# A change to a kernel

A Trainium2 kernel in raw Bass. Each change is traced through the code before it is run; then its result is given, and at the end why.

## The inputs

From the reference program:

~~~python
kernel_name = 'mk_decoder_preln_d2_seqx_r4_218c71'
~~~

The reference program's inputs, by name, type and shape:

~~~text
x: float32 [16, 256, 256]
ctx_1024: float32 [16, 256, 256]
fside_Bx1xSxS2_0: float32 [16, 1, 256, 256]
L0_attn_Wq: float32 [16, 256, 64]
L0_attn_Wk: float32 [16, 256, 64]
L0_attn_Wv: float32 [16, 256, 64]
L0_attn_Wo: float32 [16, 64, 256]
L0_attn_bq: float32 [16, 64]
L0_attn_bk: float32 [16, 64]
L0_attn_bv: float32 [16, 64]
L0_attn_bo: float32 [256]
L0_xattn_Wq: float32 [1024, 256]
L0_xattn_Wk: float32 [1024, 256]
L0_xattn_Wv: float32 [1024, 256]
L0_xattn_Wo: float32 [256, 1024]
L0_ffn_norm_weight: float32 [256]
L0_ffn_gate_w: float32 [8, 256]
L0_ffn_w1: float32 [8, 512, 256]
L0_ffn_b1: float32 [8, 512]
L0_ffn_w2: float32 [8, 256, 512]
L0_ffn_b2: float32 [8, 256]
L1_attn_w_qkv: float32 [768, 256]
L1_attn_w_out: float32 [256, 256]
L1_xattn_Wq: float32 [256, 256]
L1_xattn_bq: float32 [256]
L1_xattn_Wk: float32 [256, 256]
L1_xattn_bk: float32 [256]
L1_xattn_Wv: float32 [256, 256]
L1_xattn_bv: float32 [256]
L1_ffn_w_q: float32 [256, 512]
L1_ffn_w_k: float32 [256, 512]
L1_ffn_w_gate: float32 [256, 64]
L1_ffn_value_experts: float32 [8, 8, 256, 64]
L1_ffn_output_experts: float32 [8, 8, 64, 256]
~~~

## The kernel

This version passes the check below. Parts that the changes do not touch are left out, as marked.

~~~python
from contextlib import ExitStack
import concourse.bass as bass
from concourse import mybir
ALU = mybir.AluOpType
ACT = mybir.ActivationFunctionType
F32 = mybir.dt.float32
F32R = mybir.dt.float32r
U32 = mybir.dt.uint32
X = mybir.AxisListType.X
P = 128
D = 256
DC = D // P
S = 256
ST = S // P
B = 16
TILES = B * ST
X_PARTS = 8
MEASURED = TILES // X_PARTS
# ... lines 19 to 39 left out
    at = back % steps
# ... lines 41 to 43 left out
        if n < 0 or n >= B * steps:
            return None
        return n, at, b - over
    return b * steps + back, at, (b - over if over else b)
# ... lines 48 to 56 stand in the diff
    def whole(self, n):
        _, _, place, src = self.list[n]
        return self.stage[:, n, 0:src.shape[1]] if n < self.STAGES else place
    def load(self, eng, first, last):
        for n in range(first, min(last, len(self.list))):
            if n >= self.WINDOW:
                eng.wait_ge(self.split, n - self.WINDOW + 1)
            eng.dma_start(self.whole(n), self.list[n][3]).then_inc(self.moved[n % self.WINDOW], 16)
    def all_split(self, eng):
        eng.wait_ge(self.split, len(self.list))
    def load_rest(self, eng):
        self.load(eng, self.STAGES, len(self.list))
        self.all_split(eng)
    def round(self, nc, act, first, last):
# ... lines 71 to 76 stand in the diff
            nc.vector.tensor_tensor(self.list[n][1], self.whole(n), self.list[n][0].bitcast(F32),
                                    ALU.subtract).then_inc(self.split, 1)
def product3(nc, out, stationary, moving, start, stop, **kw):
    (sh, sl), (mh, ml) = stationary, moving
# ... lines 81 to 86 left out
def constants(nc, c, pieces, load_first):
    with nc.semaphore("s_zero") as filled, nc.semaphore("s_const") as const_ready, \
            nc.semaphore("s_stats") as stats, nc.sbuf_tensor("bn_first", [P, MEASURED, 6], F32) as bn_all, \
            nc.sbuf_tensor("spare_first", [P, 1], F32) as spare, nc.Block() as block:
        c.spent += [filled, const_ready, stats]
        @block.gpsimd
        def _(pool):
# ... lines 94 to 100 left out
            nc.gpsimd.affine_select(out=c.ident[:], in_=c.ident[:], compare_op=ALU.not_equal, fill=1.0,
                                    base=0, pattern=[[-1, P]], channel_multiplier=1).then_inc(const_ready, 1)
            for mask, fill in ((c.causal, NEG_L0), (c.causal_min, NEG_MIN)):
                nc.gpsimd.affine_select(out=mask[:, P:], in_=mask[:, P:], compare_op=ALU.is_ge, fill=fill,
                                        base=0, pattern=[[-1, P]], channel_multiplier=1).then_inc(const_ready, 1)
            ready = 3
            for mask, width in ((c.half, 64), (c.head16, 16), (c.head16k, 16)):
                n = P // width
                nc.gpsimd.affine_select(out=mask[:], in_=mask[:], compare_op=ALU.is_ge, fill=0.0, base=0,
                                        pattern=[[-width, n]], channel_multiplier=1).then_inc(const_ready, 1)
                ready += 1
                pool.wait_ge(const_ready, ready)
                nc.gpsimd.affine_select(out=mask[:], in_=mask[:], compare_op=ALU.is_ge, fill=0.0, base=width - 1,
                                        pattern=[[width, n]], channel_multiplier=-1).then_inc(const_ready, 1)
# ... lines 115 to 128 left out
        def _(dve):
            nc.vector.memset(c.eps[:], LN_EPS).then_inc(c.begun, 1)
            for n in range(MEASURED):
                if n % (TILES // X_PARTS) == 0:
                    dve.wait_ge(c.x_in[n // (TILES // X_PARTS)], 16)
# ... lines 134 to 140 left out
def batch_stats(nc, dve, c, stats, b, bn=None, mv2=None):
# ... lines 142 to 147 left out
        last = nc.vector.bn_stats(bn[:, i, :], c.x[:, bass.ds(b * ST + i, 1), :].rearrange("p a d -> p (a d)"))
# ... lines 149 to 152 left out
        last = nc.vector.bn_aggr(mv2[:, i, :], bn[:, i, :])
    last.then_inc(stats, 1)
    dve.wait_ge(stats, 3 * b + 2)
    nc.vector.tensor_scalar(c.mv[:, bass.ds(b * ST, ST), :].rearrange("p a d -> p (a d)"),
                            mv2[:].rearrange("p a d -> p (a d)"), 1.0, None, ALU.mult).then_inc(stats, 1)
def attention(nc, c, tag, pieces, w, load_next, cross=False, causal=False, bias=None, bo=None):
# ... lines 159 to 163 left out
    with ExitStack() as ctx:
        sb = lambda name, shape, dt=F32: ctx.enter_context(nc.sbuf_tensor(f"{tag}_{name}", shape, dt))
        ps = lambda name: ctx.enter_context(nc.psum_tensor(f"{tag}_{name}", [P, 512], F32))
        def sem(name):
            c.spent.append(ctx.enter_context(nc.semaphore(f"{tag}_{name}")))
            return c.spent[-1]
# ... lines 170 to 230 left out
        def _(sp):
            def context(b):
# ... lines 233 to 235 left out
                sp.dma_start(ctx_stage[:], c.dram["ctxT"][:, bass.ds(b, 1), :, :].rearrange("p a c s -> p (a c) s")).then_inc(ctx_in, 16)
                sp.dma_start(mask_stage[:], c.dram["mask"][:, bass.ds(b, 1), :, :].rearrange("p a c s -> p (a c) s")).then_inc(mask_in, 16)
# ... lines 238 to 249 left out
        def _(pe):
# ... lines 251 to 260 left out
            def project(g, s, b):
# ... lines 262 to 265 left out
                if not late(b, 1):
                    pe.wait_ge(pieces.split, s + 1)
# ... lines 268 to 350 left out
        def _(dve):
# ... lines 352 to 397 left out
            def rest_k(g, s):
                dve.wait_ge(v_ready, g + 1)
                nc.vector.tensor_tensor(kT[1][:, s % 2, :], ps_kv[:, 0:S], kT[0][:, s % 2, :].bitcast(F32),
                                        ALU.subtract).then_inc(k_ready, 1)
            def row_max(g, s, j):
# ... lines 403 to 406 left out
                for i in range(ST):
                    n = (i + 1) * P if causal else S
                    add = c.causal[:, (ST - 1 - i) * P:(ST - 1 - i) * P + n] if causal else mask[:, i, :]
# ... lines 410 to 424 left out
            def rest_z(g, s):
# ... lines 426 to 428 left out
                if bias is not None:
                    nc.vector.scalar_tensor_tensor(zT[1][:, s % 2, :], z, bias["v"][:, s:s + 1], high,
                                                   ALU.add, ALU.subtract).then_inc(zT_ready, 1)
                else:
                    nc.vector.tensor_tensor(zT[1][:, s % 2, :], z, high, ALU.subtract).then_inc(zT_ready, 1)
            def rest_inputs(b):
                flat = lambda t: t[:].rearrange("p c s -> p (c s)")
                dve.wait_ge(xnT_round, b + 1)
                nc.vector.tensor_tensor(flat(xnT[1]), ps_q[:], flat(xnT[0]).bitcast(F32), ALU.subtract).then_inc(xnT_ready, 1)
                if isinstance(b, int) and b == 0 and not cross:
                    pieces.rest(nc, dve, 1, AHEAD)
                if cross:
                    dve.wait_ge(ctx_round, b + 1)
                    nc.vector.tensor_tensor(flat(ctxT[1]), flat(ctx_stage), flat(ctxT[0]).bitcast(F32),
                                            ALU.subtract).then_inc(ctx_ready, 1)
                    if isinstance(b, int) and b == 0:
                        pieces.rest(nc, dve, 1, AHEAD)
            def add_to_x(b):
                dve.wait_ge(projected, PAIRS * b + PAIRS)
                xb = c.x[:, bass.ds(b * ST, ST), :].rearrange("p a d -> p (a d)")
                nc.vector.tensor_tensor(xb, xb, ps_out[:], ALU.add).then_inc(out_read, 1)
            def add_bias(b):
                dve.wait_ge(out_read, b + 1)
                for i in range(ST):
                    xt = c.x[:, bass.ds(b * ST + i, 1), :].rearrange("p a d -> p (a d)")
# ... lines 454 to 503 left out
        def _(act):
            nc.scalar.activation(rstd[:, 0:known], c.mv[:, 0:known, 1:2].rearrange("p a d -> p (a d)"), ACT.Sqrt,
                                 bias=c.eps[:]).then_inc(rstd_s, 1)
            def take_rest():
                act.wait_ge(measured, TILES - MEASURED + 1)
# ... lines 509 to 589 left out
            steps(act, slot)
def routed_experts(nc, c, tag, pieces, w1, w2, gate_w, b1, b2, norm_w, load_next):
    E, HID, FC, TOPS = 8, 512, 4, 2
    NT = -(-(TOPS * TILES + E - 1) // 4) * 4
# ... lines 594 to 599 stand in the diff
        sem = lambda name: c.kept.enter_context(nc.semaphore(f"{tag}_{name}"))
        rstd = sb("rstd", [P, TILES])
        ms = sb("ms", [P, TILES])
        grow = sb("grow", [P, TILES])
        move = sb("move", [P, TILES])
# ... lines 605 to 614 stand in the diff
        top = sb("top", [P, TOPS, TILES], F32, choosing)
        pick = sb("pick", [P, TILES], F32, choosing)
        diff = sb("diff", [P, TILES], F32, choosing)
        ex = sb("ex", [P, TILES], F32, choosing)
        ones_f = eq[:, 0:P // E, :].rearrange("p n e -> p (n e)")
        tri_f = eq[:, P // E:2 * P // E, :].rearrange("p n e -> p (n e)")
# ... lines 621 to 634 stand in the diff
        choosing.close()
        working = ExitStack()
        rows = sb("rows", [P, RR, D], F32, working)
        xT = [sb(f"xT{n}", [P, 2, DC, P], F32R, working) for n in range(2)]
# ... lines 639 to 641 left out
        y = sb("y", [P, RY, D], F32, working)
        working.close()
        ps_x = [ps("ps_x0"), ps("ps_x1")]
        ps_h = [ps("ps_h0"), ps("ps_h1")]
# ... lines 646 to 654 stand in the diff
        tT_ready = sem("tT_ready")
        gated = sem("gated")
        lT_ready = sem("lT_ready")
        l_ps = sem("l_ps")
        made = sem("made")
        made_pool = sem("made_pool")
# ... lines 661 to 668 stand in the diff
        x_ready = sem("x_ready")
        h_ps = sem("h_ps")
        raw_ready = sem("raw_ready")
        ht_ps = sem("ht_ps")
        gelu_done = sem("gelu_done")
        h_round = sem("h_round")
        hT_ready = sem("hT_ready")
# ... lines 676 to 682 stand in the diff
        def all_stored(eng):
            for k in range(RY):
                eng.wait_ge(y_out[k], 16 * len(range(k, NT, RY)))
        def owners(eng):
            eng.wait_ge(made, CHOICES)
            regs = [eng.alloc_register(f"{tag}_owner{n}") for n in range(WORDS)]
            eng.load(regs, owner[0:1, :])
            words = [eng.snap(r, min_val=0, max_val=16 ** PER - 1) for r in regs]
            return regs, lambda n: ((words[n // PER] >> (4 * (n % PER))) & 7).with_bounds(min_val=0, max_val=E - 1)
# ... lines 692 to 724 stand in the diff
            nc.gpsimd.memset(run[1][:, 0:Q // 2, :], 0.0).then_inc(made_pool, 1)
# ... lines 726 to 748 stand in the diff
                nc.gpsimd.tensor_copy(hT[0][:, n % 2], h[:, n % 2]).then_inc(h_round, 1)
        @block.tensor
        def _(pe):
            c.wait_weights(pe, tag)
            def turn_t(b):
                pe.wait_ge(t_ready, b + 1)
# ... lines 755 to 761 left out
            def gates(b):
                pe.wait_ge(tT_ready, b + 1)
                if b == 0:
                    pe.wait_ge(pieces.split, 1)
# ... lines 766 to 782 left out
                if b >= 2:
                    turn_gates(b - 2)
            pe.wait_ge(const_round, 2)
# ... lines 786 to 791 stand in the diff
                pe.wait_ge(rows_in[n % RR], 16 * (n // RR + 1))
                if n >= 2:
                    pe.wait_ge(x_ready, n - 1)
                for dc in range(DC):
                    last = nc.tensor.transpose(ps_x[n % 2][:, dc * P:(dc + 1) * P], rows[:, n % RR, dc * P:(dc + 1) * P], c.ident[:])
                last.then_inc(xT_ps, 1)
            def first(n):
# ... lines 799 to 835 left out
        def _(dve):
# ... lines 837 to 839 left out
            nc.vector.tensor_tensor(ms[:], rstd[:], rstd[:], ALU.mult).then_inc(root, 1)
            dve.wait_ge(root, 4)
            nc.vector.tensor_tensor(ms[:], ms[:], c.mv[:, :, 1:2].rearrange("p a d -> p (a d)"), ALU.mult).then_inc(root, 1)
# ... lines 843 to 845 left out
            nc.vector.tensor_tensor(ms[:], ms[:], rstd[:], ALU.mult).then_inc(root, 1)
            dve.wait_ge(root, 8)
            def normal(n):
                return nc.vector.tensor_scalar(t[:, n % RT, :], xt(n), mean(n), ms[:, n:n + 1], ALU.subtract, ALU.mult)
# ... lines 850 to 855 stand in the diff
            def rest_tT(b):
                dve.wait_ge(tT_round, b + 1)
                for dc in range(DC):
                    last = nc.vector.scalar_tensor_tensor(tT[1][:, b % 2, dc, :], ps_x[b % 2][:, dc * S:(dc + 1) * S], norm_w[:, dc:dc + 1],
                                                          tT[0][:, b % 2, dc, :].bitcast(F32), ALU.mult, ALU.subtract)
# ... lines 861 to 870 left out
            def done(ins):
                nonlocal k
                k += 1
                ins.then_inc(made, 1)
# ... lines 875 to 887 stand in the diff
            best(0)
            done(nc.vector.scalar_tensor_tensor(logits[:], one[:, 0].bitcast(F32), NEG_MIN, logits[:], ALU.mult, ALU.add))
            best(1)
            done(nc.vector.tensor_tensor(diff[:], top[:, 1, :], top[:, 0, :], ALU.subtract))
            dve.wait_ge(counted, 2)
            span = lambda n, shift: flat(run[n][:, Q // 2 - shift:Q // 2 - shift + Q, :])
# ... lines 894 to 901 left out
            done(nc.vector.tensor_reduce(ends[0][:, 4:4 + E], full, X, ALU.add))
            done(nc.vector.tensor_scalar(first_row[:], ends[0][:, 4:4 + E], -1.0, None, ALU.mult))
            shift, side = 1, 0
            while shift < E:
                done(nc.vector.tensor_tensor(ends[1 - side][:, 4:4 + E], ends[side][:, 4:4 + E],
# ... lines 907 to 917 stand in the diff
            done(nc.vector.tensor_tensor(flat(at), span(src, 0), ps_tot[:], ALU.subtract))
            done(nc.vector.tensor_tensor(flat(at), flat(at), ps_pre[:], ALU.add))
# ... lines 920 to 925 stand in the diff
            done(nc.vector.reciprocal(wt[:, 0, :], wt[:, 0, :]))
            done(nc.vector.tensor_tensor(wt[:, 1, :], wt[:, 0, :], ex[:], ALU.mult))
# ... lines 928 to 940 stand in the diff
                for dc in range(DC):
                    last = nc.vector.scalar_tensor_tensor(xT[1][:, n % 2, dc, :], ps_x[n % 2][:, dc * P:(dc + 1) * P], norm_w[:, dc:dc + 1],
                                                          xT[0][:, n % 2, dc, :].bitcast(F32), ALU.mult, ALU.subtract)
# ... lines 944 to 949 left out
            def rest_h(n):
                dve.wait_ge(h_round, n + 1)
                nc.vector.tensor_tensor(hT[1][:, n % 2], h[:, n % 2], hT[0][:, n % 2].bitcast(F32), ALU.subtract).then_inc(hT_ready, 1)
            def take_y(n):
# ... lines 954 to 956 left out
                nc.vector.tensor_tensor(y[:, n % RY, :], ps_y[n % 2][:, 0:D],
                                        b2[:, bass.ds(owner_of(n) * D, D)], ALU.add).then_inc(y_ready, 1)
            rest_x(0)
            for n in range(NT + 3):
                if n >= 3:
                    take_y(n - 3)
                if 2 <= n < NT + 2:
                    rest_h(n - 2)
                if n + 1 < NT:
# ... lines 966 to 971 stand in the diff
        def _(act):
            nc.scalar.activation(rstd[:], c.mv[:, :, 1:2].rearrange("p a d -> p (a d)"), ACT.Sqrt, bias=c.eps[:]).then_inc(root, 1)
            act.wait_ge(root, 5)
# ... lines 975 to 982 left out
            for b in range(B):
                act.wait_ge(tT_ps, b + 1)
                if b >= 2:
                    act.wait_ge(gated, b - 1)
                for dc in range(DC):
                    last = nc.scalar.mul(tT[0][:, b % 2, dc, :], ps_x[b % 2][:, dc * S:(dc + 1) * S], norm_w[:, dc:dc + 1])
# ... lines 989 to 1001 stand in the diff
                if n >= 2:
                    act.wait_ge(h_ps, n - 1)
                for dc in range(DC):
# ... lines 1005 to 1023 left out
def small_heads(nc, c, tag, w_qk, w_v, load_next, softmax, bq=None, bk=None, bv=None, w_out=None):
    TOPS = 2
# ... lines 1026 to 1032 left out
    with ExitStack() as ctx:
        sb = lambda name, shape: ctx.enter_context(nc.sbuf_tensor(f"{tag}_{name}", shape, F32))
        ps = lambda name: ctx.enter_context(nc.psum_tensor(f"{tag}_{name}", [P, 512], F32))
        def sem(name):
            s = ctx.enter_context(nc.semaphore(f"{tag}_{name}"))
            if not softmax:
                c.spent_l1.append(s)
            return s
# ... lines 1041 to 1045 left out
        split = sb("split", [P, 2, S])
# ... lines 1047 to 1113 left out
        def _(sp):
            if not softmax:
                load_next(sp)
            else:
                def batch(b):
                    if late(b, 1):
                        sp.wait_ge(ctx_ready, b)
                    sp.dma_start(ctx_stage[:], c.dram["ctxT"][:, bass.ds(b, 1), :, :].rearrange("p a c s -> p (a c) s")).then_inc(ctx_in, 16)
                def store_x(b):
                    sp.wait_ge(added, STEPS * b + STEPS)
                    sp.dma_start(c.mid[bass.ds(b, 1)].rearrange("b p i d -> p (b i) d"),
                                 c.x[:, bass.ds(b * ST, ST), :]).then_inc(c.mid_out, 16)
# ... lines 1126 to 1134 left out
        if not softmax:
            @block.gpsimd
            def _(pool):
                def make_keep():
                    nc.gpsimd.memset(keep[:], 1.0).then_inc(keep_made, 1)
                    pool.wait_ge(keep_made, 1)
                    for blk in (0, 2):
                        nc.gpsimd.affine_select(out=keep[:, blk * P:(blk + 1) * P], in_=keep[:, blk * P:(blk + 1) * P],
                                                compare_op=ALU.is_ge, fill=0.0, base=0, pattern=[[1, P]],
                                                channel_multiplier=-1).then_inc(keep_made, 1)
# ... lines 1145 to 1152 left out
                def add_experts(b):
                    for i in range(ST):
                        n = b * ST + i
                        xt = c.x[:, n, :]
                        pool.wait_ge(gathered[i], 16 * TOPS * (b + 1))
                        for r in range(TOPS):
                            nc.gpsimd.tensor_scalar(fetched[:, i, r, :], fetched[:, i, r, :], c.wt[:, r, n:n + 1], None,
                                                    ALU.mult).then_inc(weighted, 1)
                        pool.wait_ge(weighted, TOPS * (n - ST) + 1)
                        nc.gpsimd.tensor_tensor(xt, xt, fetched[:, i, 0, :], ALU.add).then_inc(half_sum, 1)
                        pool.wait_ge(weighted, TOPS * (n - ST) + 2)
                        pool.wait_ge(half_sum, n + 1)
                        nc.gpsimd.tensor_tensor(xt, xt, fetched[:, i, 1, :], ALU.add).then_inc(summed, 1)
# ... lines 1166 to 1170 left out
        else:
            @block.gpsimd
            def _(pool):
# ... lines 1174 to 1181 left out
                def apart(g, s, b):
# ... lines 1183 to 1186 left out
                    nc.gpsimd.tensor_scalar(split[:, s % 2, :], qk[:, s // 2, 0, :], c.half16[:, s % 2:s % 2 + 1], None,
                                            ALU.mult).then_inc(split_ready, 1)
# ... lines 1189 to 1209 left out
        def _(pe):
# ... lines 1211 to 1241 left out
            def scores(g, s):
# ... lines 1243 to 1249 left out
                for i in range(ST):
                    for j in range(J):
                        rows = slice(32 * j, 32 * j + 32)
# ... lines 1253 to 1336 left out
        def _(dve):
# ... lines 1338 to 1346 left out
            def add_first():
                for i in range(ST):
                    xt = c.x[:, i, :]
# ... lines 1350 to 1578 left out
def gated_heads(nc, c, tag, pieces, w_qk, qk_halves, w_gate, w_val, w_out, load_own):
    STEPS, E, HEADS, LAST, OUT_LAG = 4, 8, 8, 5, 4
# ... lines 1581 to 1584 left out
    with ExitStack() as ctx:
        sb = lambda name, shape, dt=F32: ctx.enter_context(nc.sbuf_tensor(f"{tag}_{name}", shape, dt))
        ps = lambda name: ctx.enter_context(nc.psum_tensor(f"{tag}_{name}", [P, 512], F32))
        sem = lambda name: ctx.enter_context(nc.semaphore(f"{tag}_{name}"))
# ... lines 1589 to 1594 left out
        rev = sb("rev", [P, ST * HEADS, E])
        gate = sb("gate", [P, ST * HEADS, E])
        eq = sb("eq", [P, ST * HEADS, E])
# ... lines 1598 to 1631 left out
        made = sem("made")
# ... lines 1633 to 1694 left out
        def _(pool):
            pool.wait_ge(xn_ready, 1)
            nc.gpsimd.iota(rev[:], pattern=[[0, ST * HEADS], [-1, E]], base=E, channel_multiplier=0,
                           allow_small_or_imprecise_dtypes=True).then_inc(revved, 1)
# ... lines 1699 to 1701 left out
            nc.gpsimd.affine_select(out=sel, in_=sel, compare_op=ALU.not_equal, fill=1.0, base=0,
                                    pattern=[[-1, E], [-E, 2], [0, 64]], channel_multiplier=1).then_inc(made, 1)
# ... lines 1704 to 1708 left out
        def _(pe):
# ... lines 1710 to 1728 left out
            def project(g, s, b):
# ... lines 1730 to 1737 left out
                for w in range(2):
                    for dc in range(DC):
                        at, first, end = ps_qk[:, w * S:(w + 1) * S], dc == 0, dc == DC - 1
# ... lines 1741 to 1758 left out
            def scores(g, s, batches):
# ... lines 1760 to 1762 left out
                for i in range(ST):
                    for j in range(2):
                        rows = slice(64 * j, 64 * j + 64)
# ... lines 1766 to 1850 left out
        def _(dve):
# ... lines 1852 to 1867 left out
                def done(ins):
                    nonlocal k
                    k += 1
                    ins.then_inc(pick_s, 1)
                    dve.wait_ge(pick_s, PICKS * b + k)
# ... lines 1873 to 1914 left out
            def row_max(g, s, j):
# ... lines 1916 to 1919 left out
                for i in range(ST):
                    n = (i + 1) * P
                    add = c.causal_min[:, (ST - 1 - i) * P:(ST - 1 - i) * P + n]
# ... lines 1923 to 1953 left out
            def slot(b, s):
# ... lines 1955 to 1985 left out
                if not late(b, WHOLE) and b == WHOLE - 1 and s >= 2:
                    for n in range(2 * s - 4, 2 * s - 2):
                        dve.wait_ge(qk_round, n + 1)
                        nc.vector.tensor_tensor(qk_rest[:, n], w_qk[:, n], qk_rounded[:, n].bitcast(F32),
                                                ALU.subtract).then_inc(qk_split, 1)
# ... lines 1991 to 1994 left out
            dve.wait_ge(made, MADE)
# ... lines 1996 to 1998 left out
        def _(act):
# ... lines 2000 to 2045 left out
            def slot(b, s):
# ... lines 2047 to 2065 left out
                if not late(b, WHOLE) and b == WHOLE - 1 and s >= 2:
                    act.wait_ge(pieces.split, len(pieces.list))
# ... lines 2068 to 2072 left out
            act.wait_ge(made, MADE)
            run_steps(act, STEPS, slot, LAST)
def layouts(v):
# ... lines 2076 to 2083 left out
    def rows(w):
        return w.reshape(-1, P, w.shape[-1]).transpose(1, 0, 2)
    x = v["x"].reshape(TILES, P, D).transpose(1, 0, 2)
    ctx = v["ctx_1024"].reshape(B, S, DC, P).transpose(3, 0, 2, 1)
# ... lines 2088 to 2113 left out
def program(nc, dram, mid, slots, y, out):
    c = Core()
    c.mid = mid
    c.slots = slots
# ... lines 2118 to 2122 left out
    with ExitStack() as ctx:
        c.kept = ctx
        sb = lambda name, shape: ctx.enter_context(nc.sbuf_tensor(name, shape, F32))
        sem = lambda name: ctx.enter_context(nc.semaphore(name))
# ... lines 2127 to 2131 left out
        c.waited = sem("waited")
# ... lines 2133 to 2142 left out
        c.slot_at = ctx.enter_context(nc.sbuf_tensor("slot_at", [P, 2, TILES], U32))
        c.x_in = [sem(f"x_in{q}") for q in range(X_PARTS)]
        loads = {}
        def load(eng, tag, dst, src):
            eng.dma_start(dst, src).then_inc(loads[tag][0], 16)
            loads[tag][1] += 16
        for tag in ("a0", "c0", "f0", "l1", "c1", "f1"):
            loads[tag] = [sem(f"w_{tag}"), 0]
        c.wait_weights = lambda eng, tag: eng.wait_ge(loads[tag][0], loads[tag][1])
# ... lines 2152 to 2162 left out
        def halves(ctx, name, shape):
            rounded = ctx.enter_context(nc.sbuf_tensor(f"{name}_rounded", [P, *shape], F32R))
            arriving = ExitStack()
            whole = arriving.enter_context(nc.sbuf_tensor(f"{name}_whole", [P, *shape], F32))
            arriving.close()
            return [rounded, ctx.enter_context(nc.sbuf_tensor(f"{name}_rest", [P, *shape], F32R)), whole]
        staging = ExitStack()
        small = staging.enter_context(nc.sbuf_tensor("small", [P, Pieces.STAGES * PIECE], F32))
        staging.close()
        qk_rounded = ctx.enter_context(nc.sbuf_tensor("f1_qk_rounded", [P, 4, 2, DC, P], F32R))
# ... lines 2173 to 2179 stand in the diff
        pieces["c0"].list += [(None, None, None, dram["c0_w"][:, n]) for n in range(Pieces.STAGES)]
        def load_c0(sp):
            pieces["c0"].load(sp, 0, Pieces.STAGES)
        with ExitStack() as room:
            c.causal = room.enter_context(nc.sbuf_tensor("causal", [P, 2 * P], F32))
            w = halves(room, "a0_w", [8, 4 * D])
            attention_pieces("a0", w)
            a0, load_a0 = weights(room, "a0", bq=[8], bk=[8], bv=[8], bo=[D])
# ... lines 2188 to 2194 left out
        flat = lambda ap: ap.rearrange("p a b m -> p (a b m)") if len(ap.shape) == 4 else ap.rearrange("p a m -> p (a m)")
# ... lines 2196 to 2200 left out
        f0, load_f0_small = weights(room_f0, "f0", norm=[DC], b1=[32], b2=[8 * D])
# ... lines 2202 to 2235 left out
        whole = ExitStack()
# ... lines 2237 to 2247 left out
def kernel(**inputs):
# ... lines 2249 to 2251 left out
    nc = bacc.Bacc("TRN2", target_bir_lowering=False, num_devices=1)
    arrays, dram = {}, {}
    for name, a in layouts({k: np.asarray(v) for k, v in inputs.items()}).items():
        arrays[f"in_{name}"] = a
        dram[name] = nc.dram_tensor(f"in_{name}", a.shape, mybir.dt.from_np(a.dtype), kind="ExternalInput").ap()
    out = nc.dram_tensor("out_x", (P, TILES, D), F32, kind="ExternalOutput").ap()
    mid = nc.dram_tensor("x_mid", (B, P, ST, D), F32, kind="Internal").ap()
    slots = nc.dram_tensor("f0_slot_rows", (72, P, D), F32, kind="Internal").ap()
    y = nc.dram_tensor("f0_slot_out", (72, P, D), F32, kind="Internal").ap()
    program(nc, dram, mid, slots, y, out)
    r = run_bass_kernel_spmd(nc, [arrays], core_ids=[0])
    return r.results[0]["out_x"].transpose(1, 0, 2).reshape(B, S, D)
~~~

## The check

Each version is built for the chip and then run in the instruction-level simulator with its race detector on. The run must end, and the outputs must be finite and agree with the reference within bounds. A version can fail by a data race, a semaphore race, a deadlock, NaN or inf, wrong values, a read of memory that it has not written, or a refusal by the build. The simulator fills memory that was never written with NaN and refuses most reads of bytes that still belong to an earlier tile.

## Change 1, to the kernel above

~~~diff
--- before.py
+++ after.py
@@ -48,9 +48,8 @@
 PIECE = 1024
 class Pieces:
     STAGES = 2
-    WINDOW = 4
-    def __init__(self, nc, ctx, tag, stage, list):
-        self.stage, self.list = stage, list
+    def __init__(self, nc, ctx, tag, stage, list, window=4):
+        self.stage, self.list, self.WINDOW = stage, list, window
         self.moved = [ctx.enter_context(nc.semaphore(f"{tag}_moved{n}")) for n in range(self.WINDOW)]
         self.rounded = ctx.enter_context(nc.semaphore(f"{tag}_rounded"))
         self.split = ctx.enter_context(nc.semaphore(f"{tag}_split"))
@@ -71,6 +70,11 @@
         for n in range(first, min(last, len(self.list))):
             act.wait_ge(self.moved[n % self.WINDOW], 16 * (n // self.WINDOW + 1))
             nc.scalar.copy(self.list[n][0], self.whole(n)).then_inc(self.rounded, 1)
+    def rest_by_pool(self, nc, pool, first, last):
+        for n in range(first, min(last, len(self.list))):
+            pool.wait_ge(self.rounded, n + 1)
+            nc.gpsimd.tensor_tensor(self.list[n][1], self.whole(n), self.list[n][0].bitcast(F32),
+                                    ALU.subtract).then_inc(self.split, 1)
     def rest(self, nc, dve, first, last):
         for n in range(first, min(last, len(self.list))):
             dve.wait_ge(self.rounded, n + 1)
@@ -594,6 +598,7 @@
     WORDS, PER = NT // 4, 4
     Q = TOPS * TILES
     RT, RR, RY = 4, 4, 3
+    GROUP = 8
     with ExitStack() as ctx:
         sb = lambda name, shape, dt=F32, room=ctx: room.enter_context(nc.sbuf_tensor(f"{tag}_{name}", shape, dt))
         ps = lambda name: ctx.enter_context(nc.psum_tensor(f"{tag}_{name}", [P, 512], F32))
@@ -605,10 +610,20 @@
         rms_eps = sb("rms_eps", [P, 1])
         wt, slot_at = c.wt, c.slot_at
         owner = sb("owner", [P, WORDS], U32)
+        ids = sb("ids", [P, NT], U32)
         choosing = ExitStack()
-        t = sb("t", [P, RT, D], F32, choosing)
-        tT = [sb(f"tT{n}", [P, 2, DC, S], F32R, choosing) for n in range(2)]
-        rev = sb("rev", [P, TILES, E], F32, choosing)
+        gating = ExitStack()
+        t = sb("t", [P, RT, D], F32, gating)
+        tT = [sb(f"tT{n}", [P, 2, DC, S], F32R, gating) for n in range(2)]
+        gating.close()
+        hot_row = sb("hot_row", [P, 2, GROUP, P], F32, choosing)
+        hot_tile = sb("hot_tile", [P, 2, GROUP, NT], F32, choosing)
+        rev = sb("rev", [P, E], F32, choosing)
+        row_no = sb("row_no", [P, P], F32, choosing)
+        block_no = sb("block_no", [P, NT], F32, choosing)
+        token_no = sb("token_no", [P, TILES], F32, choosing)
+        tile_of = sb("tile_of", [P, Q], F32, choosing)
+        row_of = sb("row_of", [P, Q], F32, choosing)
         logits = sb("logits", [P, TILES, E], F32, choosing)
         eq = sb("eq", [P, TILES, E], F32, choosing)
         one = sb("one", [P, TOPS, TILES, E], F32R, choosing)
@@ -621,14 +636,13 @@
         ones = sb("ones", [P, P], F32R, choosing)
         tri = sb("tri", [P, P], F32R, choosing)
         run = [sb(f"run{n}", [P, Q // 2 + Q, E], F32, choosing) for n in range(2)]
-        zeros = run[0][:, 0:Q // 2, :].rearrange("p n e -> p (n e)")
         step128 = sb("step128", [P, TILES], F32, choosing)
         full = logits[:].rearrange("p n e -> p (n e)").rearrange("p (e k) -> p e k", e=E)
         ends = [sb(f"ends{n}", [P, 4 + E], F32, choosing) for n in range(2)]
         first_row = sb("first_row", [P, E], F32, choosing)
         slot_f = sb("slot_f", [P, Q], F32, choosing)
-        tile_no = sb("tile_no", [P, NT, E - 1], F32, choosing)
-        owner_f = sb("owner_f", [P, NT], F32, choosing)
+        tile_no = hot_row[:, 1].rearrange("p g m -> p (g m)")[:, 0:NT * (E - 1)].rearrange("p (n e) -> p n e", e=E - 1)
+        owner_f = hot_tile[:, 1, 0, :]
         power = sb("power", [P, WORDS, PER], F32, choosing)
         word_f = sb("word_f", [P, WORDS], F32, choosing)
         lT = run[1][0:E, Q // 2:Q // 2 + 2 * S // E, :].rearrange("p n e -> p (n e)").rearrange("p (k s) -> p k s", k=2)
@@ -646,9 +660,13 @@
         ps_t = [ps("ps_t0"), ps("ps_t1")]
         ps_y = [ps("ps_y0"), ps("ps_y1")]
         ps_l, ps_pre, ps_tot = ps_y[0], ps_t[0], ps_t[1]
+        ps_ids = ps_y[1][:, 0:NT]
         root = sem("root")
         zeroed = sem("zeroed")
-        cleared = sem("cleared")
+        t_out = [sem(f"t_out{n}") for n in range(2)]
+        tile_hot = sem("tile_hot")
+        hot_ready = sem("hot_ready")
+        placed = sem("placed")
         t_ready = sem("t_ready")
         tT_ps = sem("tT_ps")
         tT_round = sem("tT_round")
@@ -661,8 +679,6 @@
         const_round = sem("const_round")
         ex_ready = sem("ex_ready")
         counted = sem("counted")
-        again = sem("again")
-        scattered = [sem(f"scattered{n}") for n in range(RT)]
         rows_in = [sem(f"rows_in{n}") for n in range(RR)]
         xT_ps = sem("xT_ps")
         x_round = sem("x_round")
@@ -676,7 +692,8 @@
         y_ps = sem("y_ps")
         y_ready = sem("y_ready")
         y_out = [sem(f"y_out{n}") for n in range(RY)]
-        CHOICES = 44
+        CHOICES = 49
+        SLOTS, PLACED = 37, 38
         xt = lambda n: c.x[:, n:n + 1, :].rearrange("p a d -> p (a d)")
         mean = lambda n: c.mv[:, n:n + 1, 0:1].rearrange("p a d -> p (a d)")
         flat = lambda ap: ap.rearrange("p a b -> p (a b)")
@@ -692,33 +709,35 @@
         block = ctx.enter_context(nc.Block())
         @block.sync
         def _(sp):
-            pieces.load_rest(sp)
+            def store_t(b):
+                sp.wait_ge(t_ready, b + 1)
+                sp.dma_start(c.slots[ST * b:ST * b + ST].rearrange("n p d -> p n d"),
+                             t[:, (ST * b) % RT:(ST * b) % RT + ST, :]).then_inc(t_out[b % 2], 16)
+            pieces.load(sp, Pieces.STAGES, 4)
+            for b in range(B):
+                store_t(b)
+                pieces.load(sp, 4 + b, 5 + b)
+            pieces.all_split(sp)
             load_next(sp)
-            for k in range(RT):
-                sp.wait_ge(scattered[k], 16 * TOPS * (TILES // RT))
-            sp.wait_ge(cleared, 16)
-            def load_rows(n):
-                if n >= RR:
-                    sp.wait_ge(xT_ps, n - RR + 1)
-                sp.dma_start(rows[:, n % RR, :], c.slots[n]).then_inc(rows_in[n % RR], 16)
             def store_y(n):
                 sp.wait_ge(y_ready, n + 1)
                 sp.dma_start(c.y[n], y[:, n % RY, :]).then_inc(y_out[n % RY], 16)
-            for n in range(NT + 8):
-                if n < NT:
-                    load_rows(n)
-                if n >= 8:
-                    store_y(n - 8)
+            for n in range(NT):
+                store_y(n)
             all_stored(sp)
         @block.gpsimd
         def _(pool):
             nc.gpsimd.memset(rms_eps[:], 1e-6).then_inc(root, 1)
-            nc.gpsimd.memset(zeros, 0.0).then_inc(zeroed, 1)
-            nc.gpsimd.iota(rev[:], pattern=[[0, TILES], [-1, E]], base=E, channel_multiplier=0,
+            nc.gpsimd.memset(run[0][:, 0:Q // 2, :], 0.0).then_inc(zeroed, 1)
+            nc.gpsimd.iota(rev[:], pattern=[[-1, E]], base=E, channel_multiplier=0,
+                           allow_small_or_imprecise_dtypes=True).then_inc(made_pool, 1)
+            nc.gpsimd.iota(row_no[:], pattern=[[1, P]], base=0, channel_multiplier=0,
+                           allow_small_or_imprecise_dtypes=True).then_inc(made_pool, 1)
+            nc.gpsimd.iota(block_no[:], pattern=[[1, NT]], base=0, channel_multiplier=0,
+                           allow_small_or_imprecise_dtypes=True).then_inc(made_pool, 1)
+            nc.gpsimd.iota(token_no[:], pattern=[[P, TILES]], base=0, channel_multiplier=1,
                            allow_small_or_imprecise_dtypes=True).then_inc(made_pool, 1)
             nc.gpsimd.iota(step128[:], pattern=[[P, TILES]], base=0, channel_multiplier=0,
-                           allow_small_or_imprecise_dtypes=True).then_inc(made_pool, 1)
-            nc.gpsimd.iota(tile_no[:], pattern=[[1, NT], [0, E - 1]], base=0, channel_multiplier=0,
                            allow_small_or_imprecise_dtypes=True).then_inc(made_pool, 1)
             for k in range(PER):
                 nc.gpsimd.memset(power[:, :, k:k + 1], float(16 ** k)).then_inc(made_pool, 1)
@@ -726,23 +745,27 @@
             for n in range(2):
                 nc.gpsimd.memset(ends[n][:, 0:4], 0.0).then_inc(made_pool, 1)
             nc.gpsimd.memset(ones_f, 1.0).then_inc(made_pool, 1)
-            pool.wait_ge(made_pool, 11)
+            pool.wait_ge(made_pool, 13)
             nc.gpsimd.affine_select(out=tri_f, in_=ones_f, compare_op=ALU.is_gt, fill=0.0, base=0,
                                     pattern=[[1, P]], channel_multiplier=-1).then_inc(made_pool, 1)
-            pool.wait_ge(zeroed, 1)
-            pool.dma_start(c.slots.rearrange("n p d -> p n d"),
-                           zeros.unsqueeze(1).broadcast_to([P, NT, D])).then_inc(cleared, 16)
             for spent in c.spent:
                 pool.sem_clear(spent)
-            pool.wait_ge(cleared, 16)
-            pool.wait_ge(made, CHOICES)
-            for n in range(TILES):
-                pool.wait_ge(again, n + 1)
-                for r in range(TOPS):
-                    pool.indirect_dma_start(c.slots.rearrange("n p d -> (n p) d"),
-                                            bass.IndirectOffsetOnAxis(ap=slot_at[:, r, n:n + 1], axis=0),
-                                            t[:, n % RT, :], None).then_inc(scattered[n % RT], 16)
+            pool.wait_ge(t_ready, B)
+            pool.wait_ge(pieces.split, 1)
+            pieces.rest_by_pool(nc, pool, 1, len(pieces.list))
+            def fetch_rows(n):
+                if n >= RR:
+                    pool.wait_ge(xT_ps, n - RR + 1)
+                pool.indirect_dma_start(rows[:, n % RR, :], None, c.slots.rearrange("n p d -> (n p) d"),
+                                        bass.IndirectOffsetOnAxis(ap=ids[:, n:n + 1], axis=0)).then_inc(rows_in[n % RR], 16)
+            for k in range(2):
+                pool.wait_ge(t_out[k], 16 * B // 2)
+            pool.wait_ge(made, PLACED)
+            for n in range(RR):
+                fetch_rows(n)
             for n in range(NT):
+                if n + RR < NT:
+                    fetch_rows(n + RR)
                 pool.wait_ge(gelu_done, n + 1)
                 if n >= 2:
                     pool.wait_ge(y_ps, n - 1)
@@ -786,6 +809,12 @@
             pe.wait_ge(made, 13)
             nc.tensor.matmul(ps_tot[:], ones[:], one[:].rearrange("p r n e -> p (r n e)"), start=True, stop=True).then_inc(counted, 1)
             nc.tensor.matmul(ps_pre[:], tri[:], one[:].rearrange("p r n e -> p (r n e)"), start=True, stop=True).then_inc(counted, 1)
+            for g in range(Q // GROUP):
+                pe.wait_ge(hot_ready, g + 1)
+                for i in range(GROUP):
+                    last = nc.tensor.matmul(ps_ids, hot_row[:, g % 2, i, :], hot_tile[:, g % 2, i, :],
+                                            start=(g == 0 and i == 0), stop=(g == Q // GROUP - 1 and i == GROUP - 1))
+                last.then_inc(placed, 1)
             regs, owner_of = owners(pe)
             pe.wait_ge(pieces.split, len(pieces.list))
             def turn_rows(n):
@@ -850,6 +879,7 @@
             def normalise(b):
                 if b >= 2:
                     dve.wait_ge(tT_ps, b - 1)
+                    dve.wait_ge(t_out[b % 2], 16 * (b // 2))
                 for i in range(ST):
                     last = normal(ST * b + i)
                 last.then_inc(t_ready, 1)
@@ -875,13 +905,13 @@
                 dve.wait_ge(made, k)
             wide = lambda ap: ap.unsqueeze(2).broadcast_to([P, TILES, E])
             dve.wait_ge(l_ps, B)
-            dve.wait_ge(made_pool, 12)
+            dve.wait_ge(made_pool, 14)
             dve.wait_ge(zeroed, 1)
             done(nc.vector.tensor_copy(flat(logits[:]), ps_l[:, 0:TILES * E]))
             def best(r):
                 done(nc.vector.tensor_reduce(top[:, r, :], logits[:], X, ALU.max))
                 done(nc.vector.tensor_tensor(eq[:], logits[:], wide(top[:, r, :]), ALU.is_equal))
-                done(nc.vector.tensor_tensor(eq[:], eq[:], rev[:], ALU.mult))
+                done(nc.vector.tensor_tensor(eq[:], eq[:], rev[:].unsqueeze(1).broadcast_to([P, TILES, E]), ALU.mult))
                 done(nc.vector.tensor_reduce(pick[:], eq[:], X, ALU.max))
                 done(nc.vector.tensor_tensor(one[:, r], eq[:], wide(pick[:]), ALU.is_equal))
             dve.wait_ge(const_round, 2)
@@ -907,11 +937,6 @@
                                              ends[side][:, 4 - shift:4 - shift + E], ALU.add))
                 shift, side = 2 * shift, 1 - side
             end = ends[side][:, 4:4 + E]
-            done(nc.vector.tensor_tensor(tile_no[:], tile_no[:], end[:, 0:E - 1].unsqueeze(1).broadcast_to([P, NT, E - 1]), ALU.is_ge))
-            done(nc.vector.tensor_reduce(owner_f[:], tile_no[:], X, ALU.add))
-            done(nc.vector.tensor_tensor(flat(power[:]), flat(power[:]), owner_f[:], ALU.mult))
-            done(nc.vector.tensor_reduce(word_f[:], power[:], X, ALU.add))
-            done(nc.vector.tensor_copy(owner[:], word_f[:]))
             done(nc.vector.tensor_tensor(first_row[:], first_row[:], end, ALU.add))
             done(nc.vector.tensor_scalar(first_row[:], first_row[:], float(P), None, ALU.mult))
             at = run[1 - src][:, Q // 2:Q // 2 + Q, :]
@@ -920,6 +945,33 @@
             done(nc.vector.tensor_tensor(at, at, first_row[:].unsqueeze(1).broadcast_to([P, Q, E]), ALU.add))
             done(nc.vector.tensor_tensor(at, at, one[:].rearrange("p r n e -> p (r n) e").bitcast(F32), ALU.mult))
             done(nc.vector.tensor_reduce(slot_f[:], at, X, ALU.add))
+            done(nc.vector.tensor_scalar(tile_of[:], slot_f[:], 1.0 / P, -(P - 1) / (2.0 * P), ALU.mult, ALU.add))
+            done(nc.vector.tensor_scalar(tile_of[:], tile_of[:], 2.0 ** 23, None, ALU.add))
+            done(nc.vector.tensor_scalar(tile_of[:], tile_of[:], -(2.0 ** 23), None, ALU.add))
+            done(nc.vector.scalar_tensor_tensor(row_of[:], tile_of[:], -float(P), slot_f[:], ALU.mult, ALU.add))
+            assert k == SLOTS, k
+            for g in range(Q // GROUP):
+                if g >= 2:
+                    dve.wait_ge(placed, g - 1)
+                each = lambda ap, n: ap.unsqueeze(2).broadcast_to([P, GROUP, n])
+                every = lambda ap, n: ap.unsqueeze(1).broadcast_to([P, GROUP, n])
+                at = slice(g * GROUP, (g + 1) * GROUP)
+                token = slice(g * GROUP % TILES, g * GROUP % TILES + GROUP)
+                nc.vector.tensor_tensor(hot_tile[:, g % 2], each(tile_of[:, at], NT), every(block_no[:], NT),
+                                        ALU.is_equal).then_inc(tile_hot, 1)
+                nc.vector.tensor_tensor(hot_row[:, g % 2], each(row_of[:, at], P), every(row_no[:], P), ALU.is_equal)
+                dve.wait_ge(tile_hot, g + 1)
+                nc.vector.tensor_tensor(hot_tile[:, g % 2], hot_tile[:, g % 2], each(token_no[:, token], NT),
+                                        ALU.mult).then_inc(hot_ready, 1)
+            dve.wait_ge(placed, Q // GROUP)
+            done(nc.vector.tensor_copy(ids[:], ps_ids))
+            assert k == PLACED, k
+            done(nc.vector.tensor_tensor(tile_no, block_no[:].unsqueeze(2).broadcast_to([P, NT, E - 1]),
+                                         end[:, 0:E - 1].unsqueeze(1).broadcast_to([P, NT, E - 1]), ALU.is_ge))
+            done(nc.vector.tensor_reduce(owner_f, tile_no, X, ALU.add))
+            done(nc.vector.tensor_tensor(flat(power[:]), flat(power[:]), owner_f, ALU.mult))
+            done(nc.vector.tensor_reduce(word_f[:], power[:], X, ALU.add))
+            done(nc.vector.tensor_copy(owner[:], word_f[:]))
             done(nc.vector.tensor_copy(slot_at[:].rearrange("p r n -> p (r n)"), slot_f[:]))
             dve.wait_ge(ex_ready, 1)
             done(nc.vector.tensor_scalar(wt[:, 0, :], ex[:], 1.0, None, ALU.add))
@@ -928,13 +980,6 @@
             done(nc.vector.tensor_scalar(grow[:], rstd[:], 1.0, None, ALU.add))
             done(nc.vector.tensor_tensor(move[:], c.mv[:, :, 0:1].rearrange("p a d -> p (a d)"), rstd[:], ALU.mult))
             assert k == CHOICES, k
-            for n in range(TILES):
-                if n >= RT:
-                    dve.wait_ge(scattered[n % RT], 16 * TOPS * (n // RT))
-                normal(n).then_inc(again, 1)
-                nc.vector.tensor_scalar(xt(n), xt(n), grow[:, n:n + 1], move[:, n:n + 1], ALU.mult, ALU.subtract)
-                if n % 2 == 0:
-                    pieces.rest(nc, dve, 1 + n // 2, 2 + n // 2)
             regs, owner_of = owners(dve)
             def rest_x(n):
                 dve.wait_ge(x_round, n + 1)
@@ -966,6 +1011,8 @@
                     rest_x(n + 1)
                 if n < NT:
                     take_raw(n)
+                if n < TILES:
+                    nc.vector.tensor_scalar(xt(n), xt(n), grow[:, n:n + 1], move[:, n:n + 1], ALU.mult, ALU.subtract)
             for r in regs:
                 dve.free_register(r)
         @block.scalar
@@ -989,13 +1036,15 @@
                 last.then_inc(tT_round, 1)
                 if b >= 1:
                     take_lT(b - 1)
+                if b % 2:
+                    pieces.round(nc, act, 1 + b // 2, 2 + b // 2)
             take_lT(B - 1)
-            act.wait_ge(made_pool, 12)
+            act.wait_ge(made_pool, 14)
             nc.scalar.copy(ones[:], ones_f).then_inc(const_round, 1)
             nc.scalar.copy(tri[:], tri_f).then_inc(const_round, 1)
             act.wait_ge(made, 13)
             nc.scalar.activation(ex[:], diff[:], ACT.Exp).then_inc(ex_ready, 1)
-            pieces.round(nc, act, 1, len(pieces.list))
+            pieces.round(nc, act, 1 + B // 2, len(pieces.list))
             regs, owner_of = owners(act)
             def round_x(n):
                 act.wait_ge(xT_ps, n + 1)
@@ -2173,7 +2222,7 @@
         room_x = ctx.enter_context(ExitStack())
         c.x = room_x.enter_context(nc.sbuf_tensor("x_sb", [P, TILES, D], F32))
         stage = small[:].rearrange("p (n m) -> p n m", n=Pieces.STAGES)
-        pieces = {tag: Pieces(nc, ctx, tag, stage, []) for tag in ("a0", "c0", "f0", "f1")}
+        pieces = {tag: Pieces(nc, ctx, tag, stage, [], window) for tag, window in (("a0", 4), ("c0", 4), ("f0", 17), ("f1", 4))}
         def attention_pieces(tag, w):
             src = dram[f"{tag}_w"]
             pieces[tag].list += [(w[0][:, n], w[1][:, n], w[2][:, n], src[:, n]) for n in range(8)]
~~~

### Trace

1. Hunks in order.
   - `Pieces` takes a `window`; `rest_by_pool` is added.
   - `GROUP = 8` and `ids` are added. `t` and `tT` move to `gating`, which is closed before `hot_row`, `hot_tile`, a smaller `rev`, `row_no`, `block_no`, `token_no`, `tile_of` and `row_of` are allocated.
   - `tile_no` and `owner_f` become views of `hot_row[:, 1]` and `hot_tile[:, 1, 0]`. `ps_ids` is a view of `ps_y[1]`.
   - Semaphores `t_out`, `tile_hot`, `hot_ready` and `placed` are added; `cleared`, `again` and `scattered` go. `CHOICES` is 49, `SLOTS` 37, `PLACED` 38.
   - SP stores `t` to `c.slots` and no longer loads rows. Pool makes more iotas, splits pieces and gathers rows by `ids`.
   - PE adds 64 one-hot matmuls. DVE waits on `t_out`, computes tile and row, builds the one-hots and updates `x` later.
   - ACT rounds pieces earlier. The f0 window becomes 17.

2. Sizes. Q = 64 and TILES = 32. NT = 4·ceil(71/4) = 72. `hot_row` is [128, 2, 8, 128], 8192 bytes a partition. `hot_tile` is 2·8·72·4 = 4608 bytes. `t` is 4·256·4 = 4096 bytes and the two `tT` are 4096 bytes each, so `gating` holds 12288 bytes. The one-hots cover 12800, so `rev` and later buffers lie beyond `gating`.

3. Pool counts. The iotas now number 5 (`rev`, `row_no`, `block_no`, `token_no`, `step128`) against 3 before. So 11 becomes 13, and 12 becomes 14 after `tri_f`. All changed waits use these numbers.

4. Can pieces stall? ACT rounds piece 1 at b=1, piece 4 at b=7 and piece 8 at b=15, then starts at 9. SP loads pieces 2 and 3 first, then piece 4+b after store b, so piece 8 is issued after store 4. The list length is in left-out lines. Pool's `rest_by_pool` waits on `rounded`, and ACT's later rounds wait for `made` 13, which DVE reaches without this Pool work. No cycle appears.

5. Can row fetching stall? `fetch_rows(4)` waits for `xT_ps` 1, from PE's transpose of row tile 0, which was fetched before the loop. At n = 67, fetch 71 waits for `xT_ps` 68. The last trips fetch nothing. PE needs `made` 49 and all splits; Pool finishes its splits before its first fetch. This closes.

6. PE reads `hot_row` after `hot_ready` g+1, incremented on the DVE instruction after the `hot_row` write. The VectorE queue is strict FIFO. Reuse at g=2 waits for `placed` 1, and g=7 waits for `placed` 6. The accumulation into `ps_ids` starts only at g=0, i=0 and stops at g=7, i=7. Both operands are fp32 in SBUF and the output is 72 columns, within one bank.

7. Who else uses the bytes at the start of `gating`? `t` occupies bytes 0 to 4095. After `gating.close()` the next allocation is `hot_row`, and `hot_row[:, 0]` is 8·128·4 = 4096 bytes: the same range. The file uses this close-then-allocate form elsewhere to share room, as with `choosing.close()` before `rows`.

8. `t` is read by `sp.dma_start(c.slots[...], t[...]).then_inc(t_out[b % 2], 16)`. For b=14 the tiles are 28 and 29, slots 0 and 1; for b=15 they are 30 and 31, slots 2 and 3. Together they read all 4096 bytes. DVE waits `t_out[b % 2] >= 16 * (b // 2)`: at b=14 and b=15 the value is 112, meaning stores 12 and 13 have landed. Full completion of stores 14 and 15 is 128 on each semaphore.

9. Does anything make DVE wait for 128 before the g=0 write of `hot_row[:, 0]`? After `rest_tT` and `normalise`, which wait for `tT_round`, `tT_ps` and at most 112 of `t_out`, its printed waits before that write are `l_ps` B, `made_pool` 14, `zeroed` 1, `const_round` 2, `counted` 2 and its own `made`. `l_ps` follows the PE gate path through `tT`, not the store. `made_pool` 14 comes before Pool's waits on `t_out`. `const_round` and `counted` come from ACT and PE, which have no `t_out` wait. `t_out` is new, so unchanged left-out lines cannot wait on it.

10. Pool alone has `pool.wait_ge(t_out[k], 128)`, and it signals nothing that DVE takes before the g=0 write. `tile_hot` g+1 orders only DVE's own work. The Trainium skill's DMA page says that only the full completion increment shows a transfer has ended; SP issuing the store is no evidence. The DMA reads of the last two stores and the DVE write of `hot_row[:, 0]` therefore touch the same bytes with no order. The suspicion stands.

11. The `tT` bytes, under `hot_row[:, 1]` and `hot_tile`, are released by `l_ps` B after the gate matmuls. `rows` covers bytes 0 to 4095 and is fetched after `t_out` 128 and `made` 38. `tile_no` is written after `made` 38 but starts at byte 4096, so those two do not meet.

12. The rounding trick. For slot 128T + r the first result is T + (2r−127)/256. With T=0 and r=0 it is −0.496. Adding 2^23 gives 8388607.504, and fp32 spacing below 2^23 is 0.5, so it stores 8388607.5; subtracting gives −0.5. This holds for r = 0 to 31, while r=32 gives −0.246 and rounds to 0. For T ≥ 1 the sum is above 2^23 and rounds to T.

13. `hot_tile` compares −0.5 with 0 to 71 and finds no match, so the ids of slots 0 to 31 stay 0. Those rows fetch token 0 in place of expert 0's first tokens, while `slot_at` still sends those tokens there. The result is finite and wrong wherever expert 0 has tokens; whether it breaks the bounds depends on the tolerance.

14. Two faults stand. The unordered `t` store against the `hot_row` write exists on every schedule and is met during the run; the misrounded slots would show only in the output comparison. The race detector is expected to report first, with wrong values as the second candidate.

Verdict before the run: it fails with a data race (chance of passing: 5 in 100).

### Result

The version failed with a data race.

~~~text
RaceCondition: Single-core race (core 0)
WRITE(f0_hot_row) without proper synchronization with prior op READ(f0_t) that updates f0_t_out0 to 128, but this WRITE only waited on f0_t_out0 >= 112. The prior op is SDMA packets on HWDGE queue of SP (qSPDynamicHW) engines 0,1,2,3,4,5,6,7,8,9,10,11,12,13,14,15 (#88 on engine 0).
Prior Instruction I-6481 :  SP DMACopy wait:S[f0_t_ready]>=15 out=[dt.float32@f0_slot_rows_set+917504:[[256, 128], [32768, 2], [1, 256]]] in=[dt.float32@f0_t_set:[[1024, 128], [256, 2], [1, 256]]] queue=qSPDynamicHW mode=Copy oob_is_err=True cce_op=AluOpType.bypass single_packet=False ant_dge_precooked=True  update:S[f0_t_out0]+=16
Current Instruction I-13270 : DVE TensorTensor out=[dt.float32@f0_hot_row_set:[[2048, 128], [1, 1024]]] in=[dt.float32@f0_row_of_set:[[64, 128], [1, 8], [0, 128]], dt.float32@f0_row_no_set:[[128, 128], [0, 8], [1, 128]]] op=AluOpType.is_equal 
~~~

## Trying a fix

Steps 8 to 10 found this: the read of `f0_t` is store 14, reaching 128 on `f0_t_out0`, while the write to `f0_hot_row` had waited for 112. Store 15 needs the same wait on `t_out[1]`. Steps 12 and 13's misrounded slots are mended too.

~~~diff
--- before.py
+++ after.py
@@ -947,8 +947,10 @@
             done(nc.vector.tensor_reduce(slot_f[:], at, X, ALU.add))
             done(nc.vector.tensor_scalar(tile_of[:], slot_f[:], 1.0 / P, -(P - 1) / (2.0 * P), ALU.mult, ALU.add))
-            done(nc.vector.tensor_scalar(tile_of[:], tile_of[:], 2.0 ** 23, None, ALU.add))
-            done(nc.vector.tensor_scalar(tile_of[:], tile_of[:], -(2.0 ** 23), None, ALU.add))
+            done(nc.vector.tensor_scalar(tile_of[:], tile_of[:], 1.5 * 2.0 ** 23, None, ALU.add))
+            done(nc.vector.tensor_scalar(tile_of[:], tile_of[:], -1.5 * 2.0 ** 23, None, ALU.add))
             done(nc.vector.scalar_tensor_tensor(row_of[:], tile_of[:], -float(P), slot_f[:], ALU.mult, ALU.add))
             assert k == SLOTS, k
+            for half in range(2):
+                dve.wait_ge(t_out[half], 16 * B // 2)
             for g in range(Q // GROUP):
                 if g >= 2:
~~~

Both waits for 128 precede every `hot_row` write, so the last two stores have finished reading `t`. Those stores wait only for `t_ready`, so no cycle is seen. `made` counts stay unchanged. At 1.5 · 2^23 the fp32 spacing is 1 on both sides, so slots 0 to 31 round to tile 0. The remaining risk is a later race or a value fault in Pool's gathers and left-out lines, which the first error hid. Chance of passing: 85 in 100.

The patched version stopped with an error in the simulator.

~~~text
RuntimeError: Attempt to update semaphore #157 f1_zT_round but it's being used by a software dma
~~~

### A second try, on top of the first

The race is gone; another fault that it hid now shows. A software DMA's semaphore number, #157, has become `f1_zT_round`, which an ordinary instruction updates. The likely route is recycling: `gathered` in `small_heads` is spent and freed, while f0's semaphores stay in `c.kept`. Window 17 adds 13 long-lived semaphores. Inside `routed_experts` six go (`cleared`, `again`, four `scattered`) and five come, so 12 more are held and f1 draws other recycled numbers. The allocator's order is not printed. A repair must give back those 12; window 5 restores the old total without touching left-out users. Window 5 alone would deadlock: piece 6 would wait for Pool's split, which waits for `t_ready` B, behind SP's stores. In this try loads and rounds inside the gate loops therefore stop at the window.

~~~diff
--- before.py
+++ after.py
@@ -717,5 +717,6 @@
             for b in range(B):
                 store_t(b)
-                pieces.load(sp, 4 + b, 5 + b)
+                pieces.load(sp, 4 + b, min(5 + b, pieces.WINDOW))
+            pieces.load(sp, pieces.WINDOW, len(pieces.list))
             pieces.all_split(sp)
             load_next(sp)
@@ -1040,5 +1041,5 @@
                     take_lT(b - 1)
                 if b % 2:
-                    pieces.round(nc, act, 1 + b // 2, 2 + b // 2)
+                    pieces.round(nc, act, 1 + b // 2, min(2 + b // 2, pieces.WINDOW))
             take_lT(B - 1)
             act.wait_ge(made_pool, 14)
@@ -1047,5 +1048,5 @@
             act.wait_ge(made, 13)
             nc.scalar.activation(ex[:], diff[:], ACT.Exp).then_inc(ex_ready, 1)
-            pieces.round(nc, act, 1 + B // 2, len(pieces.list))
+            pieces.round(nc, act, min(1 + B // 2, pieces.WINDOW), len(pieces.list))
             regs, owner_of = owners(act)
             def round_x(n):
@@ -2225,5 +2226,5 @@
         c.x = room_x.enter_context(nc.sbuf_tensor("x_sb", [P, TILES, D], F32))
         stage = small[:].rearrange("p (n m) -> p n m", n=Pieces.STAGES)
-        pieces = {tag: Pieces(nc, ctx, tag, stage, [], window) for tag, window in (("a0", 4), ("c0", 4), ("f0", 17), ("f1", 4))}
+        pieces = {tag: Pieces(nc, ctx, tag, stage, [], window) for tag, window in (("a0", 4), ("c0", 4), ("f0", 5), ("f1", 4))}
         def attention_pieces(tag, w):
             src = dram[f"{tag}_w"]
~~~

The count of held semaphores returns to that of the passing kernel, so l1 and f1 should draw compatible numbers. Pieces 1 to 4 are rounded in the gate loop. From piece 5 each load waits for the split of piece n − 5, done by Pool after ACT's round, and no DVE step lies in that chain. Remaining risks are the unseen allocator, left-out lines and a later fault in the new gathers or values. Chance of passing: 73 in 100.

The patched version passed the check.

The patched version passed, so both `t_out` waits cure the race and window 5 removes the semaphore error; it was not run on a chip. The rounding hunk was never tested alone. The recycling route guesses at left-out lines. "Must" is too strong: a repair need not give back those 12, since keeping the software DMA's semaphore apart from those that ordinary instructions update would also meet the refusal. The window hunk does not keep them apart; it restores a count with which the check finds no conflict, and the allocation behind it is not printed. The second try's account of the piece chain is also inexact. Piece 5 waits for the split of piece 0, which Pool does not do, since `rest_by_pool` starts at piece 1. DVE steps do lie in the chain: Pool's splits wait for `t_ready` B, and ACT's rounds from piece 5 on wait for `made` 13. DVE reaches both without those later pieces, so no cycle follows. Given up are window 17, loads of pieces from 5 on between the stores, and rounding of pieces 5 to 8 in ACT's gate loop.

## Why change 1 failed

The Trainium skill's DMA page gives the deciding rule: only the full completion increment shows that a DMA is done. Before the change `t` lay in `choosing` beside the other buffers, and no DMA store read it before DVE's choices. A chip has no other order here, so a late store could write one-hots as token rows to `c.slots`. The many DVE instructions between make this likely rare; not run.

The second run showed another rule: the simulator refuses an ordinary update of a semaphore that a software DMA uses. Restoring the old number of held semaphores removed the refusal. Which earlier user held the number stands in left-out lines, so recycling from l1 is only likely.

A third rule concerns rounding to a whole number by adding a constant: the sum must lie where fp32 spacing is 1, on both sides of the constant if the values can be negative.

The trace in hindsight. Steps 8 to 10 decided the race. Step 1 noted the window of 17, but no step counted the semaphores it holds, and the second run stopped on one. Step 4 rested on a left-out list length; the f0 window of 17 suggests 17 pieces, but no printed line shows it. The fault of steps 12 and 13 recounts correctly: slots 0 to 31 give −0.5, and slot 32 starts from −63/256, which rounds to 0. The patched version does not have it. Its effect on the output was not run, because the race stopped the version first.

To carry over. When a change closes a buffer's scope and reuses its bytes, check that the new write is ordered, by its own wait or through another engine's, after the full count of every DMA still reading them; the last trip of a rotating wait leaves the final stores uncovered. Count the semaphores a change holds as well, since later blocks may draw other numbers.
